# A change to a kernel

A Trainium2 kernel in raw Bass. Each change is traced through the code before it is run; then its result is given, and at the end why.

## The inputs

From the reference program:

~~~python
kernel_name = 'mk_conv_preact_d4_conv_nhwc256_r4_b1da8f'
~~~

The reference program's inputs, by name, type and shape:

~~~text
x: float32 [2, 64, 64, 64]
L0_conv_gcn_weight: float32 [256, 256]
L0_conv_gcn_bias: float32 [256]
L0_conv_gcn_qw: float32 [64, 256]
L0_conv_gcn_qb: float32 [64]
L0_conv_gcn_kw: float32 [64, 256]
L0_conv_gcn_kb: float32 [64]
L0_conv_gcn_vw: float32 [256, 256]
L0_conv_gcn_vb: float32 [256]
L0_conv_qw: float32 [64, 256]
L0_conv_qb: float32 [64]
L0_conv_kw: float32 [64, 256]
L0_conv_kb: float32 [64]
L0_conv_vw: float32 [256, 256]
L0_conv_vb: float32 [256]
L1_conv_W_in: float32 [256, 64]
L1_conv_W_conv: float32 [128, 1, 4]
L1_conv_b_conv: float32 [128]
L1_conv_W_xproj: float32 [36, 128]
L1_conv_W_dt: float32 [128, 4]
L1_conv_b_dt: float32 [128]
L1_conv_A_log: float32 [128, 16]
L1_conv_D_param: float32 [128]
L1_conv_W_out: float32 [64, 128]
L1_conv_gamma: float32 [64]
L1_conv_beta: float32 [64]
L2_conv_t_norm_w: float32 [2, 64]
L2_conv_t_Win: float32 [2, 64, 296]
L2_conv_t_Wconv: float32 [2, 160, 4]
L2_conv_t_bconv: float32 [2, 160]
L2_conv_t_dt_bias: float32 [2, 8]
L2_conv_t_A_log: float32 [2, 8]
L2_conv_t_D: float32 [2, 8]
L2_conv_t_gn_w: float32 [2, 128]
L2_conv_t_Wout: float32 [2, 128, 64]
L2_conv_b_norm_w: float32 [2, 64]
L2_conv_b_Win: float32 [2, 64, 296]
L2_conv_b_Wconv: float32 [2, 160, 4]
L2_conv_b_bconv: float32 [2, 160]
L2_conv_b_dt_bias: float32 [2, 8]
L2_conv_b_A_log: float32 [2, 8]
L2_conv_b_D: float32 [2, 8]
L2_conv_b_gn_w: float32 [2, 128]
L2_conv_b_Wout: float32 [2, 128, 64]
L3_conv_t_norm_w: float32 [2, 64]
L3_conv_t_Win: float32 [2, 64, 296]
L3_conv_t_Wconv: float32 [2, 160, 4]
L3_conv_t_bconv: float32 [2, 160]
L3_conv_t_dt_bias: float32 [2, 8]
L3_conv_t_A_log: float32 [2, 8]
L3_conv_t_D: float32 [2, 8]
L3_conv_t_gn_w: float32 [2, 128]
L3_conv_t_Wout: float32 [2, 128, 64]
L3_conv_b_norm_w: float32 [2, 64]
L3_conv_b_Win: float32 [2, 64, 296]
L3_conv_b_Wconv: float32 [2, 160, 4]
L3_conv_b_bconv: float32 [2, 160]
L3_conv_b_dt_bias: float32 [2, 8]
L3_conv_b_A_log: float32 [2, 8]
L3_conv_b_D: float32 [2, 8]
L3_conv_b_gn_w: float32 [2, 128]
L3_conv_b_Wout: float32 [2, 128, 64]
~~~

## The kernel

This version passes the check below. Parts that the changes do not touch are left out, as marked.

~~~python
from contextlib import ExitStack
import concourse.bass as bass
from concourse import mybir
F32 = mybir.dt.float32
BF16 = mybir.dt.bfloat16
ALU = mybir.AluOpType
ACT = mybir.ActivationFunctionType
AX = mybir.AxisListType
NB, L, CH = 2, 64, 64
P = NB * CH
TOK = L * L
BANK = 512
NCHUNK = TOK // BANK
NGROUP = L // 8
NH, HP, NS = 8, 16, 16
PADL = L + 3
# ... lines 17 to 20 left out
WORK = 6400
LAST1 = S1 + 2
# ... lines 23 to 29 stand in the diff
             ("nw", 1), ("gnw", 2), ("wo0", 128), ("wo1", 128)]
L0_COLS = [("gq", 128), ("gk", 128), ("gv", 512), ("gw", 512), ("gb", 2), ("gqb", 1), ("gkb", 1), ("gvb", 2),
           ("q", 128), ("qb", 1), ("k", 128), ("kb", 1), ("v", 512), ("vb", 256)]
L1_COLS = [("winx_a", 128), ("winx_b", 128), ("wca", 128), ("wcb", 128), ("wz", 128), ("wxp", 128), ("wdt", 128), ("bconv", 1),
           ("bdt", 1), ("alog", 16), ("dp", 1), ("wout", 64), ("gamma", 1), ("beta", 1)]
def width(cols):
    return sum(n for _, n in cols)
def spans(cols):
    at, out = 0, {}
# ... lines 39 to 42 left out
def program(nc, x, consts, pool_sel, state_sel, l0w, l1w, callw, out):
    ctx = ExitStack()
    with ctx:
# ... lines 46 to 48 left out
        def sg(name):
            if name not in sems:
                sems[name] = ctx.enter_context(nc.semaphore(name))
            return sems[name]
        class Order:
            def __init__(self, eng, name, base=0):
                self.eng, self.name, self.base, self.n = eng, name, base, 0
            def __call__(self, ins):
                self.n += 1
                ins.then_inc(sg(self.name), 1)
                self.eng.wait_ge(sg(self.name), self.base + self.n)
        bank = [ctx.enter_context(nc.psum_tensor(f"bank{i}", [128, BANK], F32))[:, :] for i in range(8)]
        X = sb("X", TOK)
        Y = sb("Y", TOK)
        XP = sb("XP", 1 + L * PADL + 7)
        XN = XP[:, 0:TOK]
        Z2 = sb("Z2", 2 * TOK)
        O = sb("O", TOK)
        SS = sb("SS", TOK)
        SQ = sb("SQ", TOK)
# ... lines 69 to 75 left out
        def C(name, parts=128):
            a, b = Cs[name]
            return cst[0:parts, a:b]
        ident = C("ident")
        XN3, O3, Y3 = (t.rearrange("p (i j) -> p i j", j=L) for t in (XN, O, Y))
        Z24 = Z2.rearrange("p (h i j) -> p h i j", h=2, j=L)
        XP3 = XP[:, 1:1 + L * PADL].rearrange("p (q l) -> p q l", l=PADL)
        def group_of(t3, direction, g):
            if direction == 0:
                return t3[:, :, 8 * g:8 * g + 8].rearrange("p i j -> p j i")
            return t3[:, 8 * g:8 * g + 8, :]
        def grid(t):
            return t.rearrange("p (q l) -> p q l", l=L)
        def xn_group(g):
            return XP3[:, 8 * g:8 * g + 8, 3:3 + L]
        cols_dram = nc.dram_tensor("decay_cols_kept", (2, 3, 128, 512), BF16, kind="Internal").ap()
        squares = [O[:, BANK * h:BANK * h + BANK] for h in range(2)]
# ... lines 93 to 96 left out
        XS = [[work[:, 2048 + SEQS * (2 * i + b):2048 + SEQS * (2 * i + b + 1)] for b in range(2)] for i in range(2)]
        BB = work[:, 4192:5216]
        LHS = [work[:, 5216 + 512 * i:5728 + 512 * i].bitcast(BF16) for i in range(2)]
        RHS = [SS[:, 2048 * i:2048 * i + 2048].bitcast(BF16) for i in range(2)]
        SPLIT = {name: [extra[:, 256 * (3 * i + j):256 * (3 * i + j) + 256].bitcast(BF16) for j in range(3)]
                 for i, name in enumerate("FEPQ")}
        C2 = extra[:, 3072:3584]
        TX, TBC = SQ[:, 0:512], SQ[:, 512:1024]
# ... lines 105 to 114 stand in the diff
        Dhalf = FW[:, 768:1280]
        bias_x = FW[:, 1280:1536].bitcast(BF16)
# ... lines 117 to 119 left out
        expA, hbbc = small[:, 16:17], small[:, 56:57]
# ... lines 121 to 147 left out
                        call(m, n, d, m * 4 + n * 2 + d)
                mod_post(m)
# ... lines 150 to 156 stand in the diff
                front(s, 0)
            for t in range(-2, NK1 * S1 + 5):
# ... lines 159 to 161 left out
        def y_value(m, n, d):
            return m * 5 + n * 2 + d + 1
        @block.sync
        def _(sp):
            sp.dma_start(cst, consts).then_inc(sg("constants_loaded"), 16)
            for b in range(NB):
                sp.dma_start(Otok[:, :, b, :], x_tok[b].rearrange("(t p) c -> p t c", p=128)).then_inc(
                    sg("x_loaded"), 16)
            sp.dma_start(w0, l0w).then_inc(sg("stage0_weights_loaded"), 16)
            sp.dma_start(poolS, pool_sel).then_inc(sg("stage0_weights_loaded"), 16)
            sp.dma_start(w1, l1w).then_inc(sg("stage1_weights_loaded"), 16)
            sp.dma_start(stateS, state_sel).then_inc(sg("stage1_weights_loaded"), 16)
            for d in range(2):
                sp.dma_start(raws[d], callw[d]).then_inc(sg(f"block_weights_loaded{d}"), 16)
            def call(m, n, d, c):
                def rows_of_x(g):
                    sp.wait_ge(sg("normed"), c * 8 + g + 1)
                    if g >= 2:
                        sp.wait_ge(sg("x_projected"), c * 16 + 2 * (g - 1))
                        sp.wait_ge(sg("bc_projected"), c * 8 + g - 1)
                    a = SEQS * g
                    for b in range(NB):
                        own, dst = XP[64 * b:64 * b + 64, :], XS[g % 2][b]
                        sp.dma_start(dst[0:64, :], own[:, a + 1:a + 1 + SEQS]).then_inc(sg(f"x_rows{g % 2}"), 16)
                        sp.dma_start(dst[64:128, :], own[:, a:a + SEQS]).then_inc(sg(f"x_rows{g % 2}"), 16)
                def rows_of_decay(g):
# ... lines 188 to 213 stand in the diff
                    rows_of_x(g)
                    rows_of_decay(g)
                if c + 2 < 8:
                    sp.wait_ge(sg(f"block_done{d}"), m * 2 + n + 1)
                    sp.dma_start(raws[d], callw[c + 2]).then_inc(sg(f"block_weights_loaded{d}"), 16)
            rounds(sp, lambda m: None, call, lambda m: None)
            for b in range(NB):
                sp.wait_ge(sg("out_turned"), 8)
                sp.dma_start(out_tok[b].rearrange("(t p) c -> p t c", p=128), Otok[:, :, b, :]).then_inc(
                    sg("output_stored"), 16)
            sp.wait_ge(sg("output_stored"), 32)
# ... lines 225 to 229 left out
        def _(pe):
            mm, tr = nc.tensor.matmul, nc.tensor.transpose
            def groupnorm(g):
                pe.wait_ge(sg("gn_sum"), g + 1)
                mm(bank[7][:, 0:1], C("pair"), small[:, 0:1], start=True, stop=True).then_inc(sg("gn_mean"), 1)
                pe.wait_ge(sg("gn_square"), g + 1)
                mm(bank[7][:, 8:9], C("pair"), small[:, 2:3], start=True, stop=True).then_inc(sg("gn_var"), 1)
# ... lines 237 to 321 left out
            def stage1():
# ... lines 323 to 325 left out
                def front(s, f):
# ... lines 327 to 340 left out
                    if s == 8:
                        pe.wait_ge(sg("s1_xd"), f + 1)
                        pe.wait_ge(sg("s1_z"), f + 1)
                        mm(bank[1], W1("wdt")[96:128, :], xd[96:128, :], start=True, stop=True,
                           tile_position=(96, 0)).then_inc(sg("s1_dtp"), 1)
                def slot(t):
# ... lines 347 to 364 left out
                    if 0 <= ta < NK1 * S1:
# ... lines 366 to 368 left out
                        mm(bank[7], ident, hc[ta % 4], start=(ta % S1 == 0), stop=(ta % S1 == S1 - 1),
                           skip_group_check=True).then_inc(sg("s1_acc"), 1)
# ... lines 371 to 381 left out
                for ch in range(NCHUNK):
                    pe.wait_ge(sg("ln_square"), ch + 1)
                    mm(bank[ch], C("mean64"), SQ[:, BANK * ch:BANK * ch + BANK], start=True,
                       stop=True).then_inc(sg("ln_var"), 1)
            def call(m, n, d, c):
                raw = raws[d]
# ... lines 388 to 420 stand in the diff
                        if k >= 1:
                            pe.wait_ge(sg("x_ready"), c * 16 + k)
                        mm(bank[3], ones_b[0:32, :], bias_x[0:32, :], start=True, stop=False, skip_group_check=True)
                    for j in (2 * half, 2 * half + 1):
# ... lines 425 to 432 left out
                def project_bc(g):
# ... lines 434 to 436 left out
                    for t, at in ((0, 3), (1, 1)):
                        for j in range(4):
                            src = XS[g % 2][j % 2].rearrange("p (q l) -> p q l", l=PADL)[:, :, at:at + L]
                            last = mm(bank[6][32 * j:32 * j + 32, :], wbc[t][:, 32 * j:32 * j + 32], src,
                                      start=(t == 0), stop=(t == 1), tile_position=(0, 32 * j),
                                      skip_group_check=True)
                    last.then_inc(sg("bc_projected"), 1)
                def scores(g):
# ... lines 445 to 449 left out
                def decay_logs(u):
# ... lines 451 to 454 left out
                    if u % 8 == 0:
                        pe.wait_ge(sg(f"decay_cols{r}"), (c * 4 + u // 16 + 1) * 96)
# ... lines 457 to 459 left out
                    mm(bank[2], rows[32:64, :], cols[32:64, :, :], start=True, stop=True,
                       tile_position=(32, 0)).then_inc(sg("decay_logs2"), 1)
                    if u >= 2:
                        pe.wait_ge(sg("decay_least"), c * L + u - 1)
                    mm(bank[u % 2], rows[0:32, :], cols[0:32, :, :], start=True, stop=True,
                       tile_position=(0, 0)).then_inc(sg("decay_logs1"), 1)
                def y(u):
# ... lines 467 to 472 stand in the diff
                    xs = X2[k % 2][:, 256 * j:256 * j + 256]
                    for hd in range(2):
                        for by, first_ in ((Dhalf, True), (MM[u % 2], False)):
                            for h4 in range(4):
                                h = 4 * hd + h4
                                a = 256 * hd + 64 * j
                                last = mm(bank[4 + k % 2][32 * h4:32 * h4 + 32, a:a + 64],
                                          xs[:, 32 * h:32 * h + 32], by[:, 64 * h:64 * h + 64],
                                          start=first_, stop=not first_, tile_position=(0, 32 * h4),
# ... lines 482 to 493 stand in the diff
                        last = mm(bank[7], wog[hd], Z2[:, TOK * hd + BANK * g:TOK * hd + BANK * g + BANK],
                                  start=(hd == 0), stop=(hd == 1))
                    last.then_inc(sg("out_psum"), 1)
                for tau in range(FIRST, LAST):
                    if 0 <= tau - 1 < L:
# ... lines 499 to 509 stand in the diff
            turn_in()
            groupnorm(0)
# ... lines 512 to 517 left out
        def _(act):
            A = nc.scalar.activation
            def groupnorm(g):
                act.wait_ge(sg("gn_centre"), g + 1)
                A(SQ, X, ACT.Square, bias=small[:, 1:2], accum_out=small[:, 2:3]).then_inc(sg("gn_square"), 1)
                act.wait_ge(sg("gn_var"), g + 1)
                A(small[:, 3:4], bank[7][:, 8:9], ACT.Ln, bias=C("eps5")).then_inc(sg("gn_log"), 1)
                act.wait_ge(sg("gn_log"), g + 1)
                A(small[:, 4:5], small[:, 3:4], ACT.Exp, scale=-0.5).then_inc(sg("gn_scale"), 1)
            def softplus_exp(prefix, v, e, r, base):
# ... lines 528 to 530 left out
                A(e, e, ACT.Exp, scale=-1.0).then_inc(sg(prefix + "_e"), 1)
                act.wait_ge(sg(prefix + "_e"), base + 1)
                A(r, e, ACT.Ln, bias=C("two")).then_inc(sg(prefix + "_log"), 1)
                act.wait_ge(sg(prefix + "_log"), base + 1)
                A(r, r, ACT.Exp, scale=-1.0).then_inc(sg(prefix + "_exp"), 1)
# ... lines 536 to 597 left out
            def slot(t_):
                k, s = t_ // S1, t_ % S1
                te = t_ + 2
                if te < NK1 * S1:
# ... lines 602 to 609 left out
                    A(dA[te % 2][:, :, 1:L], dt1[(te // S1) % 2].rearrange("p (s l) -> p s l", l=L)[:, :, 1:L],
                      ACT.Exp, scale=negA[:, te % S1:te % S1 + 1]).then_inc(sg("s1_dA"), 1)
                if next_front(t_) is not None:
                    front(s, next_front(t_))
                if k >= 1 and s == 4:
                    act.wait_ge(sg("s1_out"), k)
                    A(O3[:, :, (k - 1) * J1:k * J1].rearrange("p i j -> p j i"),
                      bank[1][:, 0:256].rearrange("p (j i) -> p j i", i=L), ACT.Copy).then_inc(sg("s1_stored"), 1)
# ... lines 618 to 620 left out
            chunks = [slice(BANK * ch, BANK * ch + BANK) for ch in range(NCHUNK)]
            for ch, at in enumerate(chunks):
                act.wait_ge(sg("ln_centred"), ch + 1)
                A(SQ[:, at], O[:, at], ACT.Square).then_inc(sg("ln_square"), 1)
            for ch, at in enumerate(chunks):
                act.wait_ge(sg("ln_var"), ch + 1)
                A(SS[:, at], bank[ch], ACT.Ln, bias=C("eps5")).then_inc(sg("ln_log"), 1)
                act.wait_ge(sg("ln_log"), ch + 1)
                A(SS[:, at], SS[:, at], ACT.Exp, scale=-0.5).then_inc(sg("ln_scale"), 1)
            def call(m, n, d, c):
                raw = raws[d]
                def W(name):
                    a, b = Ws[name]
                    return raw[:, a:b]
                nc.scalar.preload_act_table_set(LN_EXP)
# ... lines 636 to 671 stand in the diff
                        if k >= 1:
                            act.wait_ge(sg("x_ready"), c * 16 + k)
                        A(TX, bank[3], ACT.Tanh, scale=0.5).then_inc(sg("x_tanh"), 1)
                    g = every(tau, 8, -7, NGROUP)
                    if g is not None:
# ... lines 677 to 679 left out
                        A(TBC, bank[6], ACT.Tanh, bias=hbbc, scale=0.5).then_inc(sg("bc_tanh"), 1)
                        act.wait_ge(sg("bc_tanh"), c * 8 + g + 1)
                        A(bank[6], bank[6], ACT.Identity, bias=W("bbc")).then_inc(sg("bc_biased"), 1)
                    g = every(tau, 8, 10, NGROUP)
                    if g is not None:
                        act.wait_ge(sg("gated"), c * 16 + 2 * g + 2)
                        if g >= 1:
                            act.wait_ge(sg("squares_psum"), c * 8 + g)
# ... lines 688 to 694 stand in the diff
                        act.wait_ge(sg("gate_log"), c * 8 + g + 1)
                        A(gate, gate, ACT.Exp, scale=-0.5).then_inc(sg("gate_scale"), 1)
            rounds(act, lambda m: groupnorm(m + 2), call, lambda m: None)
            for k in range(1, 8, 2):
                act.wait_ge(sg("out_in_psum"), k + 1)
                A(O[:, BANK * k:BANK * k + BANK], bank[k], ACT.Copy).then_inc(sg("out_turned"), 1)
        @block.gpsimd
        def _(pool):
# ... lines 703 to 715 left out
            g.tensor_copy(ones_b[0:32, :], C("ones")[0:32, :])
# ... lines 717 to 720 left out
            for r in range(2):
                for h in range(8):
                    last = g.tensor_copy(RHS[r][0:64, 512 * h:512 * h + 512].rearrange("p (u l) -> p u l", l=L),
                                         C("dec_rhs")[0:64, L * h:L * h + L].unsqueeze(1).broadcast_to([64, 8, L]))
# ... lines 725 to 739 stand in the diff
                    pool.wait_ge(sg("decay_ready"), c * L + u + 1)
                    if u >= 2:
                        pool.wait_ge(sg("y_psum"), c * L + u - 1)
                    g.tensor_tensor(MM[u % 2].rearrange("p (h l) -> p h l", l=L),
                                    DK[u % 3].rearrange("p (h l) -> p h l", l=L),
# ... lines 745 to 748 left out
        def _(dve):
            v = nc.vector
            for k in range(0, 8, 2):
                dve.wait_ge(sg("in_turned"), k + 1)
                v.tensor_copy(X[:, BANK * k:BANK * k + BANK], bank[k]).then_inc(sg("x_placed"), 1)
            dve.wait_ge(sg("x_placed"), 8)
            def groupnorm(g, dst, ready):
                v.tensor_reduce(small[:, 0:1], X, AX.X, ALU.add).then_inc(sg("gn_sum"), 1)
# ... lines 757 to 759 left out
                v.tensor_scalar(dst, X, small[:, 1:2], small[:, 4:5], ALU.add, ALU.mult).then_inc(sg(ready), 1)
# ... lines 761 to 866 left out
            def softplus(k, x, e, r, y, order):
                if k == 0:
                    order(v.tensor_tensor(r, r, e, ALU.mult))
                elif k == 1:
                    order(v.tensor_tensor(y, r, r, ALU.mult))
                elif k == 2:
                    order(v.tensor_scalar(e, y, LOG1P[4], None, ALU.mult))
                elif k < 6:
                    order(v.scalar_tensor_tensor(e, e, LOG1P[6 - k], y, ALU.add, ALU.mult))
                elif k == 6:
                    order(v.scalar_tensor_tensor(e, e, LOG1P[0], r, ALU.add, ALU.mult))
                else:
                    order(v.scalar_tensor_tensor(x, x, 0.0, e, ALU.max, ALU.add))
# ... lines 880 to 948 left out
            chunks = [slice(BANK * ch, BANK * ch + BANK) for ch in range(NCHUNK)]
            for ch, at in enumerate(chunks):
                dve.wait_ge(sg("ln_mean"), ch + 1)
                v.tensor_tensor(O[:, at], O[:, at], bank[ch], ALU.subtract).then_inc(sg("ln_centred"), 1)
            dve.wait_ge(sg("ln_centred"), NCHUNK)
            order = Order(dve, "ln_order")
            for ch, at in enumerate(chunks):
                dve.wait_ge(sg("ln_scale"), ch + 1)
                order(v.scalar_tensor_tensor(O[:, at], O[:, at], W1("gamma"), SS[:, at], ALU.mult, ALU.mult))
                order(v.scalar_tensor_tensor(X[:, at], O[:, at], W1("beta"), X[:, at], ALU.add, ALU.add))
            v.memset(small[:, 59:60], 0.0).then_inc(sg("ln_done"), 1)
            def call(m, n, d, c):
                raw = raws[d]
# ... lines 962 to 973 stand in the diff
                order = Order(dve, "fold_order", c * 5)
                bx, third = W("bx")[0:32, :], [C("thirds")[0:32, j:j + 1] for j in range(3)]
                order(v.tensor_copy(bias_hi[0:32, :], bx))
                order(v.tensor_tensor(bias_rest[0:32, :], bx, bias_hi[0:32, :], ALU.subtract))
                order(v.tensor_copy(bias_mid[0:32, :], bias_rest[0:32, :]))
                order(v.tensor_tensor(bias_rest[0:32, :], bias_rest[0:32, :], bias_mid[0:32, :], ALU.subtract))
# ... lines 980 to 982 left out
                    sg("bias_parts"), 1)
# ... lines 984 to 1043 stand in the diff
                        dve.wait_ge(sg("y_psum"), c * L + 4 * (k - 1))
                    for b in range(NB):
# ... lines 1046 to 1051 left out
                def gate_b(g):
# ... lines 1053 to 1060 left out
                def gate_c(g):
                    v.scalar_tensor_tensor(C2[0:64, :], TBC[64:128, :], 1.0, bank[6][64:128, :], ALU.add,
                                           ALU.mult).then_inc(sg("bc_ready"), 1)
                def scale_scores(g):
# ... lines 1065 to 1067 left out
                    v.tensor_tensor(grid(GM[g % 2]), grid(bank[6]), C("diag2").unsqueeze(1).broadcast_to([128, 8, L]),
                                    ALU.mult).then_inc(sg("gm_ready"), 1)
                def gate_y(k):
                    dve.wait_ge(sg("y_psum"), c * L + 4 * k + 4)
# ... lines 1072 to 1077 stand in the diff
                    v.tensor_tensor(grown, bank[7], gate, ALU.mult).then_inc(sg("scaled"), 1)
                    dve.wait_ge(sg("scaled"), c * 8 + g + 1)
                    yq = group_of(Y3, d, g)
                    v.tensor_tensor(yq, yq, grid(grown), ALU.add).then_inc(sg("grown"), 1)
                for tau in range(FIRST, LAST):
                    u = tau + 2
                    if 0 <= u < L:
                        dve.wait_ge(sg("decay_logs1"), c * L + u + 1)
                        dve.wait_ge(sg("d2_copied"), c * L + u + 1)
# ... lines 1087 to 1097 stand in the diff
                dve.wait_ge(sg("grown"), c * NGROUP + NGROUP)
                v.tensor_copy(small[:, 62:63], small[:, 60:61]).then_inc(sg("y_ready"), 1)
                dve.wait_ge(sg("y_ready"), y_value(m, n, d) + 1)
# ... lines 1101 to 1103 left out
            def leave(m):
                v.tensor_tensor(X, X, Y, ALU.add).then_inc(sg("x_added"), 1)
# ... lines 1106 to 1109 left out
            for k in range(0, 8, 2):
                dve.wait_ge(sg("out_in_psum"), k + 1)
                v.tensor_copy(O[:, BANK * k:BANK * k + BANK], bank[k]).then_inc(sg("out_turned"), 1)
def _constants():
# ... lines 1114 to 1130 left out
    for k, sign in ((0, 1.0), (32, -1.0)):
        for j in range(3):
            for h in range(8):
                rhs[k + 6 + 8 * j + h] = col // 64 == h
# ... lines 1135 to 1140 stand in the diff
    c["mask16"] = np.where((p[:, None] // 8) == k16[None, :], 0.0, -1e30)
    c["maskbc"] = np.where(b[:, None] == k16[None, :], 0.0, -1e30)
    c["ones"] = np.ones((128, 128))
    c["eps6"], c["eps6x4"], c["eps5"] = (np.full((128, 1), e) for e in (1e-6, 4e-6, 1e-5))
    pos = np.linspace(0.0, 15.0, 64).astype(f)
    lo = (5 * l) // 21
# ... lines 1147 to 1168 left out
def _pack(cols, given):
    import numpy as np
    out = np.zeros((128, width(cols)), np.float32)
    at = spans(cols)
    for name, a in given.items():
        lo, hi = at[name]
# ... lines 1175 to 1191 left out
def _stage1(w):
# ... lines 1193 to 1201 left out
    for at in (0, 32, 64):
# ... lines 1203 to 1205 left out
    wdt = np.zeros((128, 128), np.float32)
# ... lines 1207 to 1212 left out
def _block(norm_w, Win, Wconv, bconv, dt_bias, A_log, D, gn_w, Wout):
# ... lines 1214 to 1232 left out
    for hd in range(2):
        wz = np.zeros((2, 64, 4, 2, 16), np.float32)
# ... lines 1235 to 1239 left out
    wdt = np.zeros((2, 64, 48), np.float32)
    for b in range(2):
        wdt[b, :, 16 + 8 * b:24 + 8 * b] = Win[:, 288:296]
    g["wdt"], g["bdt"] = wdt.reshape(128, 48), np.tile(dt_bias, 16)
# ... lines 1244 to 1269 left out
~~~

## The check

Each version is built for the chip and then run in the instruction-level simulator with its race detector on. The run must end, and the outputs must be finite and agree with the reference within bounds. A version can fail by a data race, a semaphore race, a deadlock, NaN or inf, wrong values, a read of memory that it has not written, or a refusal by the build. The simulator fills memory that was never written with NaN and refuses most reads of bytes that still belong to an earlier tile. The race detector takes semaphore waits and drains, with what follows from them, as order. Queue order serves between TensorE's matmuls and transposes, except in the row-tile case below; on another engine it does not order a compute instruction's write after an earlier compute instruction's read, whatever the distance. It also counts as data races, when nothing orders them, two engines on one PSUM bank and 32-partition quadrant, reads included; two matmuls from different row tiles of one tiling mode into one bank and quadrant; and two Pool instructions in which different Q7 cores both read or both write the same 16 partitions, the cores being counted from each operand's start partition. A wait on an engine's compute instruction covers its earlier compute instructions. Most reads of SBUF or PSUM bytes last written under another tensor's name are refused, padding included.

## Change 1, to the kernel above

~~~diff
--- before.py
+++ after.py
@@ -23,7 +23,7 @@
 LN_EXP = "natural_log_exp_and_others"
 LOG1P = (2.00000000788, 0.666663159351, 0.400248537234, 0.279614188352, 0.281746572615)
 CONST_COLS = [("ident", 128), ("mean64", 128), ("pair", 128), ("ssum", 128), ("diag2", 64), ("stack", 64),
-              ("restart", 512), ("dec_rhs", 512), ("dec_lhs", 128), ("thirds", 3), ("two", 1), ("mask16", 16), ("maskbc", 16), ("ones", 128), ("eps6", 1), ("eps6x4", 1), ("eps5", 1),
+              ("restart", 512), ("dec_rhs", 512), ("dec_lhs", 128), ("thirds", 3), ("mean2", 32), ("widen", 128), ("two", 1), ("mask16", 16), ("maskbc", 16), ("ones", 128), ("eps6", 1), ("eps6x4", 1), ("eps5", 1),
               ("interp", 512), ("wy", 64)]
 CALL_COLS = [("wx", 128), ("cxa", 128), ("cxb", 128), ("wbc", 128), ("cbca", 128), ("cbcb", 128),
              ("bx", 128), ("bbc", 1), ("wz0", 128), ("wz1", 128), ("wdt", 48), ("bdt", 1), ("alog", 1), ("dh", 8),
@@ -105,10 +105,17 @@
         GM = [SQ[:, 1024 + 512 * i:1536 + 512 * i] for i in range(2)]
         MM = [SQ[:, 2048 + 512 * i:2560 + 512 * i] for i in range(2)]
         DK = [SQ[:, 3072:3584], SQ[:, 3584:4096], O[:, 3072:3584]]
-        tz = [SQ[:, 512 * i:512 * i + 512] for i in range(4)]
+        scale2 = [O[:, 512 * i:512 * i + 512] for i in range(2)]
+        wide = [2, 3, 4, 5, 6, 7, 0, 1]
         DT, dte, dtr, dty = (O[:, 512 * i:512 * i + 512] for i in range(4))
         dA_, dF, dE, dL = (O[:, 2048 + 512 * i:2560 + 512 * i] for i in range(4))
         dP, dQ, rest_v, rest_p = (SQ[:, 2048 + 512 * i:2560 + 512 * i] for i in range(4))
+        rest_e = SQ[:, 1536:2048]
+        tz = [dte, dtr, dty]
+        def z_place(i):
+            return (i % 3, (4, 5, 7)[i % 3]) if i < 8 else (2, 7)
+        Z_SLOTS = {-8: (3, 4), -7: (5, 6), -6: (7,), -5: (8,), -3: (9,), -1: (10,), 1: (11,), 3: (12,), 5: (13,),
+                   7: (14,), 9: (15,)}
         wxa, wxb = FW[:, 0:128], FW[:, 128:256]
         wbc = [FW[:, 256 + 128 * t:384 + 128 * t] for t in range(2)]
         wog = [FW[:, 512 + 128 * h:640 + 128 * h] for h in range(2)]
@@ -150,7 +157,7 @@
         def every(tau, period, offset, count):
             i, r = divmod(tau - offset, period)
             return i if r == 0 and 0 <= i < count else None
-        LAST, FIRST = L + 15, -9
+        LAST, FIRST = L + 16, -9
         RH, RC = 4, 4
         def slots_of_states(slot, front):
             for s in range(S1):
@@ -188,26 +195,30 @@
                     if g >= 2:
                         sp.wait_ge(sg("decay_logs1"), c * L + 8 * (g - 1))
                         sp.wait_ge(sg("decay_logs2"), c * L + 8 * (g - 1))
-                    for k, name in enumerate("PQ"):
+                    for k, (name, ready) in enumerate((("P", "split_P"), ("Q", "split_Q"))):
+                        if g == 0:
+                            sp.wait_ge(sg(ready), c + 1)
                         for j in range(3):
-                            r0 = 32 * k + 2 * j
-                            sp.dma_start(RHS[g % 2][r0:r0 + 2, :], cols_dram[k, j, 16 * g:16 * g + 16, :].rearrange(
-                                "(b h) n -> b (h n)", h=8)).then_inc(sg(f"decay_cols{g % 2}"), 16)
                             l0 = 32 * k + 6 + 8 * j
                             for b in range(NB):
                                 rows = slice(16 * g + 8 * b, 16 * g + 8 * b + 8)
                                 sp.dma_start(LHS[g % 2][l0:l0 + 8, :].rearrange("p (u b l) -> p u b l", b=2, l=L)[
                                     :, :, b, :], SPLIT[name][j][rows, :].rearrange("h (u l) -> h u l", l=L)).then_inc(
                                     sg(f"decay_rows{g % 2}"), 16)
+                    if g == 0:
+                        sp.wait_ge(sg("decay_stored"), (c + 1) * 96)
+                    for k in range(2):
+                        for j in range(3):
+                            r0 = 32 * k + 2 * j
+                            sp.dma_start(RHS[g % 2][r0:r0 + 2, :], cols_dram[k, j, 16 * g:16 * g + 16, :].rearrange(
+                                "(b h) n -> b (h n)", h=8)).then_inc(sg(f"decay_cols{g % 2}"), 16)
                 rows_of_x(0)
                 rows_of_x(1)
-                sp.wait_ge(sg("split_p"), c + 1)
-                for k, name in enumerate("FE"):
+                sp.wait_ge(sg("zeroed"), 1)
+                for k, (name, ready) in enumerate((("F", "split_F"), ("E", "split_E"))):
+                    sp.wait_ge(sg(ready), c + 1)
                     for j in range(3):
                         sp.dma_start(cols_dram[k, j], SPLIT[name][j]).then_inc(sg("decay_stored"), 16)
-                sp.wait_ge(sg("split_v"), c + 1)
-                sp.wait_ge(sg("decay_stored"), (c + 1) * 96)
-                sp.wait_ge(sg("zeroed"), 1)
                 rows_of_decay(0)
                 rows_of_decay(1)
                 for g in range(2, NGROUP):
@@ -388,33 +399,39 @@
                 def W(name):
                     a, b = Ws[name]
                     return raw[:, a:b]
-                for ch in range(NCHUNK):
-                    pe.wait_ge(sg("squared"), c * NCHUNK + (ch + 1))
-                    mm(bank[ch], C("mean64"), SQ[:, BANK * ch:BANK * ch + BANK], start=True,
-                       stop=True).then_inc(sg("norm_ms"), 1)
+                for g in range(NGROUP):
+                    pe.wait_ge(sg(f"squared{g % 2}"), c * 4 + g // 2 + 1)
+                    j = 32 * (g % 4)
+                    last = mm(bank[g // 4][j:j + 32, :], C("mean2"), SQ[:, BANK * g:BANK * g + BANK], start=True,
+                              stop=True, tile_position=(0, j), skip_group_check=True)
+                    if g % 4 == 3:
+                        last.then_inc(sg("norm_ms"), 1)
+                for g in range(NGROUP):
+                    pe.wait_ge(sg("norm_scale"), c * 2 + g // 4 + 1)
+                    if g == 6:
+                        pe.wait_ge(sg("norm_log"), c * 2 + 2)
+                    j = 32 * (g % 4)
+                    mm(bank[wide[g]], C("widen")[j:j + 32, :], scale2[g // 4][j:j + 32, :], start=True, stop=True,
+                       tile_position=(j, 0)).then_inc(sg("norm_wide"), 1)
                 pe.wait_ge(sg(f"block_weights_loaded{d}"), (m * 2 + n) * 16 + 16)
                 def z(i):
-                    if i >= 4:
-                        pe.wait_ge(sg("z_ready"), c * 16 + (i - 3))
-                    else:
-                        pe.wait_ge(sg("norm_log"), c * NCHUNK + (i + 1))
-                        pe.wait_ge(sg("normed"), c * NCHUNK + (i // 2 + 1))
-                    mm(bank[i % 4], W(f"wz{i % 2}"), xn_group(i // 2), start=True, stop=True).then_inc(
-                        sg("z_psum"), 1)
-                for i in range(4):
-                    z(i)
-                pe.wait_ge(sg("normed"), c * NCHUNK + NCHUNK)
+                    t, to = z_place(i)
+                    if i >= 8:
+                        pe.wait_ge(sg("z_ready"), c * 16 + i)
+                    elif i >= 3:
+                        pe.wait_ge(sg("z_ready"), c * 16 + (i - 2))
+                    mm(bank[to], W(f"wz{i % 2}"), xn_group(i // 2), start=True, stop=True).then_inc(sg("z_psum"), 1)
                 for g in range(4):
+                    pe.wait_ge(sg("normed"), c * NCHUNK + 2 * g + 2)
                     for x_ in range(2):
-                        last = mm(bank[4][32 * g:32 * g + 32, :], W("wdt")[:, 16 - 16 * x_:48 - 16 * x_],
+                        last = mm(bank[2][32 * g:32 * g + 32, :], W("wdt")[:, 16 - 16 * x_:48 - 16 * x_],
                                   xn_group(2 * g + x_), start=(x_ == 0), stop=(x_ == 1), tile_position=(0, 32 * g),
                                   skip_group_check=True)
                 last.then_inc(sg("dt_psum"), 1)
-                for i in range(4, 16):
+                for i in range(3):
                     z(i)
                 pe.wait_ge(sg("folded"), c + 1)
                 pe.wait_ge(sg("dt_added"), c + 1)
-                pe.wait_ge(sg("z_ready"), c * 16 + 16)
                 def project_x(k, half):
                     if half == 0:
                         pe.wait_ge(sg(f"x_rows{k // 2 % 2}"), (c * 4 + k // 4 + 1) * 64)
@@ -467,6 +484,7 @@
                     k, j = u // 4, u % 4
                     if j == 0:
                         pe.wait_ge(sg("x_ready"), c * 16 + k + 1)
+                        pe.wait_ge(sg("z_ready"), c * 16 + 8)
                         if k >= 2:
                             pe.wait_ge(sg("gated"), c * 16 + k - 1)
                     pe.wait_ge(sg("mixed"), c * L + u + 1)
@@ -482,12 +500,12 @@
                                           skip_group_check=True)
                     last.then_inc(sg("y_psum"), 1)
                 def sum_squares(g):
-                    pe.wait_ge(sg("gated_squared"), c * 8 + g + 1)
+                    pe.wait_ge(sg("squares_added"), c * 8 + g + 1)
                     if g >= 1:
                         pe.wait_ge(sg("scaled"), c * 8 + g)
-                    for hd in range(2):
-                        last = mm(bank[7], C("ssum"), squares[hd], start=(hd == 0), stop=(hd == 1))
-                    last.then_inc(sg("squares_psum"), 1)
+                    else:
+                        pe.wait_ge(sg("z_ready"), c * 16 + 16)
+                    mm(bank[7], C("ssum"), squares[0], start=True, stop=True).then_inc(sg("squares_psum"), 1)
                 def project_out(g):
                     pe.wait_ge(sg("gate_log"), c * 8 + g + 1)
                     for hd in range(2):
@@ -499,11 +517,13 @@
                         y(tau - 1)
                     if 0 <= tau + 3 < L:
                         decay_logs(tau + 3)
+                    for i in Z_SLOTS.get(tau, ()):
+                        z(i)
                     for half in range(2):
                         k = every(tau, 4, half - 6, 16)
                         if k is not None:
                             project_x(k, half)
-                    for offset, work_ in ((-8, project_bc), (-4, scores), (11, sum_squares), (13, project_out)):
+                    for offset, work_ in ((-8, project_bc), (-4, scores), (12, sum_squares), (14, project_out)):
                         g = every(tau, 8, offset, NGROUP)
                         if g is not None:
                             work_(g)
@@ -636,36 +656,44 @@
                 act.wait_ge(sg(f"block_weights_loaded{d}"), (m * 2 + n) * 16 + 16)
                 A(expA, W("alog"), ACT.Exp).then_inc(sg("expA_ready"), 1)
                 act.wait_ge(sg("y_ready"), y_value(m, n, d))
-                for g, at in enumerate(chunks):
-                    A(grid(SQ[:, at]), group_of(Y3, d, g), ACT.Square).then_inc(sg("squared"), 1)
-                for ch, at in enumerate(chunks):
-                    act.wait_ge(sg("norm_ms"), c * NCHUNK + (ch + 1))
-                    A(O[:, at], bank[ch], ACT.Ln, bias=C("eps6")).then_inc(sg("norm_log"), 1)
-                    act.wait_ge(sg("norm_log"), c * NCHUNK + (ch + 1))
-                    A(O[:, at], O[:, at], ACT.Exp, scale=-0.5).then_inc(sg("norm_scale"), 1)
+                for g in range(0, NGROUP, 2):
+                    A(grid(SQ[:, BANK * g:BANK * g + BANK]), group_of(Y3, d, g), ACT.Square).then_inc(
+                        sg("squared0"), 1)
+                for half in range(2):
+                    act.wait_ge(sg("norm_ms"), c * 2 + half + 1)
+                    A(scale2[half], bank[half], ACT.Ln, bias=C("eps6")).then_inc(sg("norm_log"), 1)
+                    act.wait_ge(sg("norm_log"), c * 2 + half + 1)
+                    A(scale2[half], scale2[half], ACT.Exp, scale=-0.5).then_inc(sg("norm_scale"), 1)
                 softplus_exp("dt", DT, dte, dtr, c)
-                for i in range(16):
-                    if i == 8:
-                        nc.scalar.preload_act_table_set(LN_EXP)
-                        act.wait_ge(sg("dt_bounded"), c + 1)
-                        A(dL, dL, ACT.Ln).then_inc(sg("dL_ready"), 1)
-                    act.wait_ge(sg("z_psum"), c * 16 + (i + 1))
-                    if i >= 4:
-                        act.wait_ge(sg("z_ready"), c * 16 + (i - 3))
-                    A(tz[i % 4], bank[i % 4], ACT.Tanh, scale=0.5).then_inc(sg("z_tanh"), 1)
+                act.wait_ge(sg("dt_bounded"), c + 1)
+                A(dL, dL, ACT.Ln).then_inc(sg("dL_ready"), 1)
+                for j, (src, ready) in enumerate(((dE, "dE_ready"), (rest_e, "rest_E"))):
+                    act.wait_ge(sg(ready), c + 1)
+                    A(SPLIT["E"][j], src, ACT.Copy).then_inc(sg("cast_E"), 1)
+                def z(i):
+                    t, at_ = z_place(i)
+                    act.wait_ge(sg("z_psum"), c * 16 + i + 1)
+                    if i >= 8:
+                        act.wait_ge(sg("z_ready"), c * 16 + i)
+                    elif i >= 3:
+                        act.wait_ge(sg("z_ready"), c * 16 + (i - 2))
+                    A(tz[t], bank[at_], ACT.Tanh, scale=0.5).then_inc(sg("z_tanh"), 1)
+                for i in range(3):
+                    z(i)
                 act.wait_ge(sg("folded"), c + 1)
-                act.wait_ge(sg("z_ready"), c * 16 + 16)
                 for tau in range(FIRST, LAST):
-                    u = tau + 1
-                    if 0 <= u < L:
-                        act.wait_ge(sg("decay_least"), c * L + u + 1)
-                        A(DK[u % 3], DK[u % 3], ACT.Exp).then_inc(sg("decay_ready"), 1)
                     u = tau + 2
                     if 0 <= u < L:
                         act.wait_ge(sg("decay_logs2"), c * L + u + 1)
                         if u >= 2:
                             act.wait_ge(sg("decay_least"), c * L + u - 1)
                         A(D2C[u % 2], bank[2], ACT.Copy).then_inc(sg("d2_copied"), 1)
+                    u = tau + 1
+                    if 0 <= u < L:
+                        act.wait_ge(sg("decay_least"), c * L + u + 1)
+                        A(DK[u % 3], DK[u % 3], ACT.Exp).then_inc(sg("decay_ready"), 1)
+                    for i in Z_SLOTS.get(tau, ()):
+                        z(i)
                     k = every(tau, 4, -4, 16)
                     if k is not None:
                         act.wait_ge(sg("x_projected"), c * 16 + k + 1)
@@ -688,7 +716,7 @@
                         for hd in range(2):
                             last = A(squares[hd], Z2[:, TOK * hd + BANK * g:TOK * hd + BANK * g + BANK], ACT.Square)
                         last.then_inc(sg("gated_squared"), 1)
-                    g = every(tau, 8, 12, NGROUP)
+                    g = every(tau, 8, 13, NGROUP)
                     if g is not None:
                         act.wait_ge(sg("squares_psum"), c * 8 + g + 1)
                         A(gate, bank[7], ACT.Ln, bias=C("eps6x4")).then_inc(sg("gate_log"), 1)
@@ -725,15 +753,13 @@
             last.then_inc(sg("zeroed"), 1)
             pool.wait_ge(sg("zeroed"), 1)
             def call(m, n, d, c):
-                order = Order(pool, "split_order_p", c * 6)
-                for name, src, ready in (("F", dF, "dF_ready"), ("E", dE, "dE_ready")):
-                    hi, mid, lo = SPLIT[name]
-                    pool.wait_ge(sg(ready), c + 1)
-                    order(g.tensor_copy(hi, src))
-                    order(g.tensor_tensor(rest_p, src, hi, ALU.subtract))
-                    order(g.tensor_copy(mid, rest_p))
-                    last = g.tensor_tensor(lo, rest_p, mid, ALU.subtract)
-                last.then_inc(sg("split_p"), 1)
+                order = Order(pool, "split_order_p", c * 3)
+                hi, mid, lo = SPLIT["F"]
+                pool.wait_ge(sg("dF_ready"), c + 1)
+                order(g.tensor_copy(hi, dF))
+                order(g.tensor_tensor(rest_p, dF, hi, ALU.subtract))
+                order(g.tensor_copy(mid, rest_p))
+                g.tensor_tensor(lo, rest_p, mid, ALU.subtract).then_inc(sg("split_F"), 1)
                 for u in range(L):
                     if u % 8 == 0:
                         pool.wait_ge(sg("gm_ready"), c * 8 + u // 8 + 1)
@@ -962,12 +988,24 @@
                 def W(name):
                     a, b = Ws[name]
                     return raw[:, a:b]
+                dve.wait_ge(sg("y_ready"), y_value(m, n, d))
+                for g in range(1, NGROUP, 2):
+                    yg = group_of(Y3, d, g)
+                    v.tensor_tensor(grid(SQ[:, BANK * g:BANK * g + BANK]), yg, yg, ALU.mult).then_inc(
+                        sg("squared1"), 1)
                 dve.wait_ge(sg("zeroed"), 1)
                 dve.wait_ge(sg(f"block_weights_loaded{d}"), (m * 2 + n) * 16 + 16)
                 v.tensor_tensor(wxa, W("wx"), W("cxa"), ALU.mult)
                 v.tensor_tensor(wxb, W("wx"), W("cxb"), ALU.mult)
                 for tp, cw in ((0, "cbca"), (1, "cbcb")):
                     v.tensor_tensor(wbc[tp], W("wbc"), W(cw), ALU.mult)
+                for g in range(NGROUP):
+                    dve.wait_ge(sg("norm_wide"), c * NCHUNK + (g + 1))
+                    v.scalar_tensor_tensor(xn_group(g), group_of(Y3, d, g), W("nw"), grid(bank[wide[g]]), ALU.mult,
+                                           ALU.mult).then_inc(sg("normed"), 1)
+                dve.wait_ge(sg("normed"), c * NCHUNK + NCHUNK)
+                dve.wait_ge(sg("dt_psum"), c + 1)
+                v.tensor_scalar(DT, bank[2], W("bdt"), None, ALU.add).then_inc(sg("dt_added"), 1)
                 for hd in range(2):
                     v.tensor_scalar(wog[hd], W(f"wo{hd}"), W("gnw")[:, hd:hd + 1], None, ALU.mult)
                 v.tensor_scalar(hbbc, W("bbc"), 0.5, None, ALU.mult)
@@ -984,60 +1022,53 @@
                 dve.wait_ge(sg("bias_parts"), 2 * c + 1)
                 v.tensor_tensor(bias_mid[0:32, :], bias_mid[0:32, :], bias_hi[0:32, :], ALU.add).then_inc(
                     sg("bias_parts"), 1)
+                order = Order(dve, "block_order", c * 16)
+                dve.wait_ge(sg("dt_exp"), c + 1)
+                for i in range(8):
+                    softplus(i, DT, dte, dtr, dty, order)
+                v.tensor_scalar(dL, DT, 1e-36, 0.125, ALU.max, ALU.mult).then_inc(sg("dt_bounded"), 1)
+                dve.wait_ge(sg("expA_ready"), c + 1)
+                order(v.tensor_scalar(dA_, DT, expA, -1.0, ALU.mult, ALU.mult))
+                v.tensor_tensor_scan(dF, C("restart"), dA_, 0.0, ALU.mult, ALU.add).then_inc(sg("dF_ready"), 1)
+                dve.wait_ge(sg("dF_ready"), c + 1)
+                v.tensor_tensor(dE, dF, dA_, ALU.subtract).then_inc(sg("dE_ready"), 1)
+                dve.wait_ge(sg("dE_ready"), c + 1)
+                dve.wait_ge(sg("dL_ready"), c + 1)
+                order(v.tensor_tensor(dP, dL, dF, ALU.subtract))
+                dve.wait_ge(sg("cast_E"), 2 * c + 1)
+                v.tensor_tensor(rest_e, dE, SPLIT["E"][0], ALU.subtract).then_inc(sg("rest_E"), 1)
+                hi, mid, lo = SPLIT["P"]
+                order(v.tensor_copy(hi, dP))
+                order(v.tensor_tensor(rest_v, dP, hi, ALU.subtract))
+                order(v.tensor_copy(mid, rest_v))
+                v.tensor_tensor(lo, rest_v, mid, ALU.subtract).then_inc(sg("split_P"), 1)
+                dve.wait_ge(sg("cast_E"), 2 * c + 2)
+                v.tensor_tensor(SPLIT["E"][2], rest_e, SPLIT["E"][1], ALU.subtract).then_inc(sg("split_E"), 1)
+                hi, mid, lo = SPLIT["Q"]
+                order(v.tensor_tensor(dQ, dL, dE, ALU.add))
+                order(v.tensor_copy(hi, dQ))
+                dve.wait_ge(sg("split_P"), c + 1)
+                order(v.tensor_tensor(rest_v, dQ, hi, ALU.subtract))
+                order(v.tensor_copy(mid, rest_v))
+                v.tensor_tensor(lo, rest_v, mid, ALU.subtract).then_inc(sg("split_Q"), 1)
                 dve.wait_ge(sg("bias_parts"), 2 * c + 2)
                 v.tensor_tensor(bias_x[0:32, :].rearrange("p (u x) -> p u x", x=128),
                                 bias_mid[0:32, :].unsqueeze(1).broadcast_to([32, 4, 128]),
                                 bias_rest[0:32, :].unsqueeze(1).broadcast_to([32, 4, 128]), ALU.add)
-                dve.wait_ge(sg("expA_ready"), c + 1)
                 v.scalar_tensor_tensor(Dhalf.rearrange("p (h l) -> p h l", l=L),
                                        W("dh").unsqueeze(2).broadcast_to([128, 8, L]), 0.5,
                                        C("stack").unsqueeze(1).broadcast_to([128, 8, L]), ALU.mult,
                                        ALU.mult).then_inc(sg("folded"), 1)
-                dve.wait_ge(sg("y_ready"), y_value(m, n, d))
-                for g in range(NGROUP):
-                    dve.wait_ge(sg("norm_scale"), c * NCHUNK + (g + 1))
-                    v.scalar_tensor_tensor(xn_group(g), group_of(Y3, d, g), W("nw"),
-                                           grid(O[:, BANK * g:BANK * g + BANK]), ALU.mult, ALU.mult).then_inc(
-                        sg("normed"), 1)
-                dve.wait_ge(sg("normed"), c * NCHUNK + NCHUNK)
-                dve.wait_ge(sg("dt_psum"), c + 1)
-                v.tensor_scalar(DT, bank[4], W("bdt"), None, ALU.add).then_inc(sg("dt_added"), 1)
-                order = Order(dve, "block_order", c * 17)
-                def split(name, src):
-                    hi, mid, lo = SPLIT[name]
-                    order(v.tensor_copy(hi, src))
-                    order(v.tensor_tensor(rest_v, src, hi, ALU.subtract))
-                    order(v.tensor_copy(mid, rest_v))
-                    return v.tensor_tensor(lo, rest_v, mid, ALU.subtract)
-                for i in range(16):
-                    ch, hd = i // 2, i % 2
+                def gate_z(i):
+                    t, at_ = z_place(i)
                     dve.wait_ge(sg("z_tanh"), c * 16 + (i + 1))
-                    v.scalar_tensor_tensor(Z2[:, TOK * hd + BANK * ch:TOK * hd + BANK * ch + BANK], tz[i % 4], 1.0,
-                                           bank[i % 4], ALU.add, ALU.mult).then_inc(sg("z_ready"), 1)
-                    if i < 4:
-                        if i == 0:
-                            dve.wait_ge(sg("dt_exp"), c + 1)
-                        softplus(2 * i, DT, dte, dtr, dty, order)
-                        softplus(2 * i + 1, DT, dte, dtr, dty, order)
-                    if i == 4:
-                        v.tensor_scalar(dL, DT, 1e-36, 0.125, ALU.max, ALU.mult).then_inc(sg("dt_bounded"), 1)
-                        order(v.tensor_scalar(dA_, DT, expA, -1.0, ALU.mult, ALU.mult))
-                    if i == 5:
-                        v.tensor_tensor_scan(dF, C("restart"), dA_, 0.0, ALU.mult, ALU.add).then_inc(
-                            sg("dF_ready"), 1)
-                        dve.wait_ge(sg("dF_ready"), c + 1)
-                        v.tensor_tensor(dE, dF, dA_, ALU.subtract).then_inc(sg("dE_ready"), 1)
-                        dve.wait_ge(sg("dE_ready"), c + 1)
-                    if i == 8:
-                        dve.wait_ge(sg("dL_ready"), c + 1)
-                        order(v.tensor_tensor(dP, dL, dF, ALU.subtract))
-                        order(v.tensor_tensor(dQ, dL, dE, ALU.add))
-                    if i == 10:
-                        split("P", dP)
-                    if i == 12:
-                        split("Q", dQ).then_inc(sg("split_v"), 1)
-                dve.wait_ge(sg("split_v"), c + 1)
-                dve.wait_ge(sg("split_p"), c + 1)
+                    a = TOK * (i % 2) + BANK * (i // 2)
+                    v.scalar_tensor_tensor(Z2[:, a:a + BANK], tz[t], 1.0, bank[at_], ALU.add, ALU.mult).then_inc(
+                        sg("z_ready"), 1)
+                for i in range(3):
+                    gate_z(i)
+                for name in ("split_P", "split_Q", "split_E", "split_F"):
+                    dve.wait_ge(sg(name), c + 1)
                 def gate_x(k):
                     dve.wait_ge(sg("x_tanh"), c * 16 + k + 1)
                     if k >= 2:
@@ -1072,6 +1103,9 @@
                     z = Z2.rearrange("p (h n) -> p h n", h=2)[:, :, 256 * k:256 * k + 256]
                     v.tensor_tensor(z, bank[4 + k % 2].rearrange("p (h n) -> p h n", h=2), z, ALU.mult).then_inc(
                         sg("gated"), 1)
+                def add_squares(g):
+                    dve.wait_ge(sg("gated_squared"), c * 8 + g + 1)
+                    v.tensor_tensor(squares[0], squares[0], squares[1], ALU.add).then_inc(sg("squares_added"), 1)
                 def grow(g):
                     dve.wait_ge(sg("out_psum"), c * 8 + g + 1)
                     dve.wait_ge(sg("gate_scale"), c * 8 + g + 1)
@@ -1087,11 +1121,13 @@
                         if u >= 3:
                             dve.wait_ge(sg("mixed"), c * L + u - 2)
                         v.tensor_tensor(DK[u % 3], bank[u % 2], D2C[u % 2], ALU.min).then_inc(sg("decay_least"), 1)
+                    for i in Z_SLOTS.get(tau, ()):
+                        gate_z(i)
                     for offset, work_ in ((-3, gate_x), (5, gate_y)):
                         k = every(tau, 4, offset, 16)
                         if k is not None:
                             work_(k)
-                    for offset, work_ in ((-6, gate_b), (-5, gate_c), (-2, scale_scores), (14, grow)):
+                    for offset, work_ in ((-6, gate_b), (-5, gate_c), (-2, scale_scores), (11, add_squares), (15, grow)):
                         g = every(tau, 8, offset, NGROUP)
                         if g is not None:
                             work_(g)
@@ -1135,6 +1171,8 @@
             for bb in range(2):
                 lhs[k + 2 * j + bb] = sign * (b == bb)
     c["dec_rhs"], c["dec_lhs"] = rhs, lhs
+    c["mean2"] = (b[:, None] == np.arange(32)[None, :]) / 64.0
+    c["widen"] = (p % 32)[:, None] == b[None, :]
     c["thirds"] = p[:, None] == np.arange(3)[None, :]
     c["two"] = np.full((128, 1), 2.0)
     k16 = np.arange(16) // 8
~~~

### Trace

1. The diff, hunk by hunk.
 - Constants: adds `mean2` (32 columns) and `widen` (128).
 - Aliases: adds `scale2` (O 0:1024) and `rest_e` (SQ 1536:2048). `tz` moves from SQ to `dte`/`dtr`/`dty` (O 512:2048). Adds `z_place` and `Z_SLOTS`.
 - `LAST` grows by one.
 - Sync: row and column DMAs reordered; waits become `split_P/Q/F/E`.
 - PE: norm by col tiles into banks 0-1, then a widen into eight banks; dt moves to bank 2; z moves to banks 4, 5 and 7 and is spread over the loop; one `sum_squares` matmul.
 - ACT: even squares, two Ln/Exp halves, two E casts, z in slots, gate one tau later.
 - Pool: splits F only.
 - DVE: odd squares, norm scaling, the softplus/split chain moved, `block_order` base changed from `c * 17` to `c * 16`, `gate_z`, `add_squares`.
 - `_constants`: the values of the two new constants.

2. Norm, first trips. ACT writes SQ chunks 0, 2, 4, 6 (`squared0`) and DVE writes 1, 3, 5, 7 (`squared1`), four each per call; PE waits `c * 4 + g // 2 + 1`. For g=0 that is 1, for g=7 it is 4: consistent. Both writers wait `y_ready`, behind the previous call's `grown`. g=0..3 fill rows 0, 32, 64 and 96 of bank 0 as column tiles of one row tile, which is allowed. Are the rows that hold no mean harmful? Columns 2-31 of `mean2` are zero, Ln gets 1e-6, Exp gives about 1000, and `widen` multiplies those rows by 0. Finite, closed.

3. Widen. K=32 at partitions j, tile (j,0), banks 2, 3, 4, 5, 6, 7, 0, 1. Each row tile has its own bank, so no two row tiles meet in one. g=6 into bank 0 waits `norm_log` c*2+2, so ACT's reads of banks 0 and 1 are over. DVE waits `norm_wide` c*8+g+1. Closed.

4. dt in bank 2: for g=0 PE waits `normed` c*8+2, after DVE read bank 2 (its g=0). DT (O 0:512) overwrites `scale2[0]` after DVE has seen `norm_wide` c*8+8, so PE's reads are done. `z(0..2)` into banks 4, 5 and 7 follow `normed` c*8+8. Closed.

5. z rotation. z(3) uses tz[0] and bank 4 and waits `z_ready` c*16+1, which is item 0. z(8) uses tz[2] and bank 7, last used by item 5, and waits c*16+8. z(15) at tau 9 waits c*16+15. `sum_squares(0)` at tau 12 waits c*16+16 before taking bank 7; y at tau 1 waits c*16+8 before banks 4 and 5. Does `tz` overwrite softplus scratch still being read? ACT has waited `dt_bounded`, which DVE issues after the eight softplus instructions. Closed as far as that wait covers DVE's earlier ones. Where `gate`, `grown` and `D2C` lie is in left-out lines.

6. Splits across engines. E: ACT casts hi after `dE_ready`, DVE waits `cast_E` 2c+1 and writes `rest_e`, ACT waits `rest_E` c+1 and casts mid, DVE waits 2c+2 and writes lo (`split_E`). No cycle. Sync waits `split_F`, `split_E`, `split_P`, `split_Q` before the matching DMAs and `decay_stored` (c+1)*96 before reading DRAM back. Six column DMAs per g still give 96. Closed.

7. Pool order: three ordered instructions, base `c * 3`. Matches.

8. DVE `order = Order(dve, "block_order", c * 16)`. How many ordered instructions does one call issue? `for i in range(8): softplus(...)`: every branch calls `order` once, 8. `order(v.tensor_scalar(dA_, ...))`: 9. `order(... dP ...)`: 10. P's hi, rest_v, mid: 11, 12, 13. dQ: 14. Q's hi, rest_v, mid: 15, 16, 17. The instructions for dL, dF, dE, `rest_e` and the lo parts use other semaphores. The count is 17, which equals the old base step `c * 17` (8 + dA_ + dP + dQ + 6). The new base is 16.

9. Run by hand. Call c=0: base 0, waits 1 to 17, each met only by its own increment; the semaphore ends at 17. Call c=1: base 16. The first ordered instruction, `order(v.tensor_tensor(r, r, e, ALU.mult))`, increments to 18 on completion, but `wait_ge(..., 16 + 1)` is already met by the leftover 17. The next, `v.tensor_tensor(y, r, r, ALU.mult)`, reads `dtr` with no wait on its writer. Its own wait is 18, met by the first instruction. The third reads `y` (`dty`) just after the second writes it, with only the first awaited. The lag is one instruction at c=1, two at c=2, seven at c=7.

10. Could another wait stand between? `softplus` 0 and 1 are adjacent in `for i in range(8)`, with only the `Order` wait between them; `dt_exp` is waited before the loop. Does queue order cover it? The Trainium skill's VectorE page states that the flush after each op does not make a same-engine read-after-write safe, measured stale without a semaphore. So the write of `dtr` and its read are unordered from call 1 on, on every schedule. Further victims: `v.tensor_scalar(dL, DT, ...)` reads DT with the last softplus unawaited, and the `dA_` scan reads `dA_` with its writer unawaited.

11. Is it instead a semaphore race? All increments of `block_order` come from one engine in order, and only that engine waits on it; the low thresholds are simply met early. What is left unordered is the memory. Nor is it a deadlock, since no threshold is higher than what arrives.

12. Remaining places. `add_squares` waits `gated_squared` c*8+g+1; `sum_squares` waits `squares_added`. ACT's next squares wait `squares_psum`, behind PE's read. `grow` at tau 15+8*7=71 is covered: `LAST` is 80, so tau reaches 79. Closed.

13. Weighing: call 0 is clean; the certain fault is in call 1, where the leftover 17 in `block_order` satisfies the first wait and DVE reads `dtr` with nothing ordering it after its write. No earlier fault shows in the printed lines. The forecast is a data race report.

Verdict before the run: it fails with a data race (chance of passing: 4 in 100).

### Result

The version failed with a data race.

~~~text
RaceCondition: Single-core race (core 0)
READ(O) without proper synchronization with prior op WRITE(O) which is DVE instruction #1118, but this READ is only synchronized with DVE instructions through #1116.
Prior Instruction I-31717 : DVE TensorTensor wait:S[dt_exp]>=2 out=[dt.float32@O_set+1024:[[4096, 128], [1, 512]]] in=[dt.float32@O_set+1024:[[4096, 128], [1, 512]], dt.float32@O_set+512:[[4096, 128], [1, 512]]] op=AluOpType.mult  update:S[block_order]++1
Current Instruction I-31719 : DVE TensorTensor wait:S[block_order]>=17 out=[dt.float32@O_set+1536:[[4096, 128], [1, 512]]] in=[dt.float32@O_set+1024:[[4096, 128], [1, 512]], dt.float32@O_set+1024:[[4096, 128], [1, 512]]] op=AluOpType.mult  update:S[block_order]++1
~~~

## Trying a fix

Steps 8 to 10 found this fault. The message's read, DVE TensorTensor I-31719 waiting `block_order` >= 17, is call 1's second softplus instruction; the unawaited write of `dtr` (O+1024) is I-31717, DVE instruction #1118, with order reaching only #1116. The base step must equal the 17 ordered instructions.

~~~diff
--- before.py
+++ after.py
@@ -1023,5 +1023,5 @@
                 v.tensor_tensor(bias_mid[0:32, :], bias_mid[0:32, :], bias_hi[0:32, :], ALU.add).then_inc(
                     sg("bias_parts"), 1)
-                order = Order(dve, "block_order", c * 16)
+                order = Order(dve, "block_order", c * 17)
                 dve.wait_ge(sg("dt_exp"), c + 1)
                 for i in range(8):
~~~

With base c * 17, call c waits for 17c + 1 to 17c + 17, and each threshold is met only by its own increment, so every ordered write is awaited before the next DVE instruction. The patch adds no instruction or space. The other printed bases, 3 for Pool and 5 for `fold_order`, appear consistent, although one `fold_order` line is left out. The risk is a second fault later in call 1 or beyond that this race hid. Chance of passing: 88 in 100.

The patched version passed the check.

The run confirms that with base `c * 17` the race is gone and nothing it hid fails the check; the patched version was not run on a chip. The patch cures the fault, restores only the waits the chain needs and gives up no part of the change but the base `c * 16`. The forecast's "one `fold_order` line is left out" is a guess: four ordered instructions are printed, and lines 980 to 982 are left out. No other printed place needs mending.

## Why change 1 failed

The rule comes from the code: `Order` waits for `self.base + self.n`, so its base must rise per call by the number of ordered instructions. The first kernel's `c * 17` protected the same `softplus` lines.

The kind of hazard, a same-engine read-after-write without a wait, is real on a chip: the Trainium skill's VectorE page names as measured stale cases a `[P,1]` scalar and a tile's tail. A whole 512-column read is not among them.

The trace in hindsight. Steps 8 and 9 decided it, and both hold.

The result settles step 11's doubt: the report is a data race. Step 10's further victims, `dL` reading DT and the scan reading `dA_`, have the same cause. No run reported them by name, and in the patched version the same line restores their waits. Step 5 left the places of `gate`, `grown` and `D2C` to left-out lines, and step 2 took the mean columns without the left-out definition of `b`; the run of the patched version raises no objection to either.

To carry over. When a change moves or renumbers a chain that waits on a running semaphore count, count the increments one call issues and compare that with the base step; an undershoot shows only from the second call on, where leftover counts satisfy the first waits.
